# A change to a kernel

A Trainium2 kernel in Tile. Each change is traced through the code before it is run; then its result is given, and at the end why.

## The inputs

From the reference program:

~~~python
kernel_name = 'mk_recurrent_d1_jaxref_r8_9c4b99'
~~~

The reference program's inputs, by name, type and shape:

~~~text
L0_attn_u: float32 [2, 1024, 512]
L0_attn_Lambda_ri: float32 [64, 2]
L0_attn_p_ri: float32 [64, 2]
L0_attn_q_ri: float32 [64, 2]
L0_attn_Vc_ri: float32 [64, 64, 2]
L0_attn_Ct_ri: float32 [1, 64, 2]
L0_attn_Bp: float32 [64, 1]
L0_attn_D: float32 [1]
L0_attn_log_step: float32 [1]
L0_ffn_w1: float32 [1376, 512]
L0_ffn_w3: float32 [1376, 512]
L0_ffn_w2: float32 [512, 1376]
L0_ffn_lora_A1: float32 [16, 512]
L0_ffn_lora_B1: float32 [1376, 16]
L0_ffn_lora_A3: float32 [16, 512]
L0_ffn_lora_B3: float32 [1376, 16]
L0_ffn_lora_A2: float32 [16, 1376]
L0_ffn_lora_B2: float32 [512, 16]
~~~

## The kernel

This version passes the check below. Parts that the changes do not touch are left out, as marked.

~~~python
import heapq
import itertools
import math
from collections import deque
from contextlib import ExitStack
import concourse.bass as bass
import concourse.tile as tile
from concourse import mybir
from concourse.masks import make_identity, make_upper_triangular
from concourse._compat import with_exitstack
F32 = mybir.dt.float32
I32 = mybir.dt.int32
AF = mybir.ActivationFunctionType
ALU = mybir.AluOpType
P = 128
DIM = 512
NDC = DIM // P
NST = 64
HID = 1376
NHC = (HID + P - 1) // P
R = 16
LORA_SCALE = 32.0 / 16.0
EPS = 1e-5
TB = 512
NTT = TB // P
NPAIR = NHC // 2
LAST = 2 * NPAIR
LASTR = HID - LAST * P
HALF = DIM // 2
JW = 2 * P
LSPLIT = 6 * P
A_AT = {1: 0, 2: 1, 3: 6, 4: 2, 5: 3, 6: 4, 7: 5}
B_AT = {1: 0, 2: 1, 3: 2, 4: 6, 5: 3, 6: 4, 7: 5}
PLACES = ((1, 0), (6, 3), (2, 4), (7, 5), (5, 6), (3, 9), (4, 13))
SOON = ((1, 0), (6, 3), (2, 4), (7, 5), (5, 6), (3, 9), (4, 11))
def newton_rsqrt(nc, pool, v, shape):
    y = pool.tile(shape, F32, tag="rs_y", name="rs_y")
    t = pool.tile(shape, F32, tag="rs_t", name="rs_t")
    nc.vector.tensor_scalar(
        y.bitcast(I32), v.bitcast(I32), -0.5, float(0x5F3759DF), ALU.mult, ALU.add
    )
    for _ in range(3):
        nc.vector.tensor_tensor(t, y, y, ALU.mult)
        nc.vector.scalar_tensor_tensor(t, t, -0.5, v, ALU.mult, ALU.mult)
        nc.vector.scalar_tensor_tensor(y, t, 1.5, y, ALU.add, ALU.mult)
    return y
def exp_neg(nc, pool, x, times):
    magic = 1.5 * 2.0**23
    n = pool.tile([P, 1], F32, tag="ex_n", name="ex_n")
    nx = pool.tile([P, 1], F32, tag="ex_x", name="ex_x")
    r = pool.tile([P, 1], F32, tag="ex_r", name="ex_r")
    p = pool.tile([P, 1], F32, tag="ex_p", name="ex_p")
    two_n = pool.tile([P, 1], I32, tag="ex_2n", name="ex_2n")
# ... lines 54 to 74 left out
    out = pool.tile([P, 1], F32, tag="ex_out", name="ex_out")
# ... lines 76 to 101 left out
):
    nc = tc.nc
    NB = x.shape[0] // TB
    NSB = NB // 2
    NJ = TB // JW
# ... lines 107 to 111 left out
    const = ctx.enter_context(tc.tile_pool(name="const", bufs=1))
    dram = ctx.enter_context(
        tc.tile_pool(name="dram", bufs=1, space=bass.MemoryType.DRAM)
    )
    small = ctx.enter_context(tc.tile_pool(name="small", bufs=2))
    psum = ctx.enter_context(
        tc.tile_pool(name="psum", bufs=1, space=bass.MemoryType.PSUM)
    )
    banks = {"x": 2, "y": 2, "w": 2, "aux": 2}
    def bank(tag):
        return psum.tile([P, 512], F32, tag=tag, name=tag, bufs=banks[tag])
    def aux():
        return bank("aux")
    g_dram = dram.tile([NSB * NJ, P, NHC, 2, JW], F32, name="g_dram")
    b12_dram = dram.tile([P, NSB, 2, TB], F32, name="b12_dram")
    i12_dram = dram.tile([P, 3, TB], F32, name="i12_dram")
    UNITS, HOLD = 2 * NSB * NJ, NSB * NJ
    o_dram = dram.tile([HOLD, 2, P, DIM], F32, name="o_dram")
    ident = const.tile([P, P], F32, name="ident")
    tri = const.tile([P, P], F32, name="tri")
    conv = const.tile([P, DIM], F32, name="conv")
    xpool = ctx.enter_context(tc.tile_pool(name="xpool", bufs=1))
    wpool = ctx.enter_context(tc.tile_pool(name="wpool", bufs=2))
    xr = xpool.tile([P, 3, NSB, 2, TB], F32, name="xr")
    tin = ctx.enter_context(ExitStack())
    tinpool = tin.enter_context(tc.tile_pool(name="tinpool", bufs=1, side="right"))
    up = ctx.enter_context(ExitStack())
    upool = up.enter_context(tc.tile_pool(name="upool", bufs=1))
    xt = upool.tile([P, 4, NSB, 2, TB], F32, name="xt")
    t_in = {
        i: tinpool.tile([P, 7, TB], F32, name=f"t_in{i}") for i in (6, 7, 4)
    }
    b12 = [
        upool.tile([P, 2, TB], F32, tag=tag, name=f"b12_{sb}")
        for sb, tag in enumerate(("u3_one", "u3_three"))
    ]
    def value(tag="s"):
        return upool.tile([P, TB], F32, tag=tag, name=tag, bufs={"s": 10, "c": 4}[tag])
    events, now = [], [0.0]
    def at(place, what):
        heapq.heappush(events, (place, next(count), what))
    def after(delay, what):
        at(now[0] + delay, what)
    count = itertools.count()
    def load_x(b):
        room = (None, None, t_in[4], t_in[6])[b]
        tiles = []
        for tt in range(NTT):
            t = value() if room is None else room[:, tt, :]
            nc.sync.dma_start(out=t, in_=x[bass.ds(b * TB + tt * P, P), :])
            tiles.append(t)
        return tiles
    norms, sums_of_x = {}, {}
    def norm_tile(*blocks):
        mv = small.tile([P, len(blocks) * NTT, 2], F32, tag="mv", name="mv")
        for n, b in enumerate(blocks):
            norms[b] = mv[:, n * NTT : (n + 1) * NTT, :]
        return mv
    def norm_stats(b, tiles):
        for tt in tiles:
            stats = small.tile([P, 6], F32, tag="stats", name="stats")
            nc.vector.bn_stats(stats, x_in[b][tt])
            nc.vector.bn_aggr(norms[b][:, tt, :], stats)
    def act_sums(b, tt):
        if tt == 0:
            sums_of_x[b] = small.tile([P, 3, NTT], F32, tag="act_sums", name="act_sums")
        nc.scalar.activation(
            value("c"), x_in[b][tt], AF.Copy, accum_out=sums_of_x[b][:, 0, tt : tt + 1]
        )
    def act_means(b):
        sums = sums_of_x[b]
        nc.gpsimd.tensor_scalar(sums[:, 1, :], sums[:, 0, :], -1.0 / DIM, None, mult)
        nc.gpsimd.tensor_scalar(norms[b][:, :, 0], sums[:, 0, :], 1.0 / DIM, None, mult)
    def act_squares(b, tt):
        one = slice(tt, tt + 1)
        nc.scalar.activation(
            value("c"),
            x_in[b][tt],
            AF.Square,
            bias=sums_of_x[b][:, 1, one],
            accum_out=sums_of_x[b][:, 2, one],
        )
    def act_variances(b):
        nc.gpsimd.tensor_scalar(
            norms[b][:, :, 1], sums_of_x[b][:, 2, :], 1.0 / DIM, None, mult
        )
    def norm_root(mv, *blocks):
        n = len(blocks) * NTT
        veps = small.tile([P, n], F32, tag="veps", name="veps")
        nc.vector.tensor_scalar(veps, mv[:, :, 1], EPS, None, add)
        rstd = newton_rsqrt(nc, small, veps, [P, n])
        shift = small.tile([P, n], F32, tag="shift", name="shift")
        nc.vector.scalar_tensor_tensor(shift, mv[:, :, 0], -1.0, rstd, mult, mult)
        for n, b in enumerate(blocks):
            norms[b] = [t[:, n * NTT : (n + 1) * NTT] for t in (rstd, shift)]
    def normalize(b, on_act=(0, 2)):
        rstd, shift = norms[b]
        for tt, t in enumerate(x_in[b]):
            one = slice(tt, tt + 1)
            if tt in on_act:
                nc.scalar.activation(
                    t, t, AF.Identity, bias=shift[:, one], scale=rstd[:, one]
                )
            else:
                nc.gpsimd.tensor_scalar(t, t, rstd[:, one], shift[:, one], mult, add)
    def transpose(b, tiles, tag="aux"):
        sb, low = divmod(b, 2)
        for tt in tiles:
            ps = bank(tag)
            for dc in range(NDC):
                nc.tensor.transpose(
                    ps[:, dc * P : (dc + 1) * P],
                    x_in[b][tt][:, dc * P : (dc + 1) * P],
                    ident,
                )
            at_ = slice(tt * P, (tt + 1) * P)
            halves = ps.rearrange("p (c k t) -> p c k t", c=2, k=2)
            if low == 0:
                nc.scalar.copy(xr[:, 0:2, sb, :, at_], halves)
            else:
                nc.scalar.copy(b12[sb][:, :, at_], halves[:, 0])
                nc.scalar.copy(xr[:, 2, sb, :, at_], halves[:, 1])
    def outer_token_sum(sb, name):
        b11, b21, b22 = (xr[:, i, sb] for i in range(3))
        t = [xt[:, i, sb] for i in range(4)]
        one, other = {
            1: (b12[sb], b11),
            2: (t[2], b11),
            3: (b22, b12[sb]),
            4: (b21, t[1]),
        }[name]
        nc.vector.tensor_tensor(t[name - 1], one, other, add if name == 2 else sub)
    def spill():
        for sb in range(NSB):
            nc.sync.dma_start(out=b12_dram[:, sb], in_=b12[sb])
        nc.sync.dma_start(out=i12_dram, in_=xr[:, :, 1, 0, :])
    def inner_token_sum(name, raw):
        src, lo, n = (xr, 0, 3) if raw else (xt, 3, 4)
        to = {i: t[:, lo : lo + n, :] for i, t in t_in.items()}
        b11, b21, b12_, b22 = (src[:, :, s, k, :] for s in range(2) for k in range(2))
        if name == 3:
            nc.vector.tensor_tensor(to[7], b22, b12_, sub)
        elif name == 2:
            nc.vector.tensor_tensor(to[6], to[7], b11, add)
        elif name == 4:
            nc.vector.tensor_tensor(to[4], b21, to[6], sub)
        else:
            nc.vector.tensor_tensor(b12_, b12_, b11, sub)
    def token_operand(i, j):
        n = B_AT[i]
        if j in t_in:
            return t_in[j][:, n, :]
        s, k = {1: (0, 0), 2: (0, 1), 5: (1, 0), 3: (1, 1)}[j]
        return (xr[:, n] if n < 3 else xt[:, n - 3])[:, s, k, :]
    lora = {}
    def lora_tiles():
        lora["d"] = const.tile([P, DIM], F32, tag="lo_d", name="lo_d")
        lora["h"] = const.tile([P, LSPLIT], F32, tag="lo_h", name="lo_h")
    def load_lora(srcs, queue, halves):
        for half in halves:
            lo, hi = ((0, LSPLIT), (LSPLIT, HID))[half]
            for i, (d, h) in enumerate(srcs):
                rows = slice(32 * (len(srcs) * half + i), 32 * (len(srcs) * half + i) + R)
                queue.dma_start(out=lora["d"][rows, :], in_=d)
                queue.dma_start(out=lora["h"][rows, : hi - lo], in_=h[:, lo:hi])
    def lora_factors(group, n, lo, width):
        half = int(lo >= LSPLIT)
        rows = slice(32 * (n * half + group), 32 * (n * half + group) + R)
        lo -= half * LSPLIT
        return lora["d"][rows, :], lora["h"][rows, lo : lo + width]
    def lora_product(ps, v, dc, lo, n, start=True):
        d, h = lora_factors(v, 2, lo, n)
        nc.tensor.matmul(
            ps,
            lhsT=d[:, dc * P : (dc + 1) * P],
            rhs=h,
            start=start,
            stop=True,
            skip_group_check=True,
        )
    def merge(to, ps):
        nc.vector.scalar_tensor_tensor(to, ps, LORA_SCALE, to, mult, add)
    def load_pair(c):
        w = wpool.tile([P, 8, 2, 2, P], F32, tag="w", name="w")
        for v, src in enumerate((w1T, w3T)):
            for half in range(2):
                slot = (1, 2, 0, 3)[2 * v + half]
                rows = src[half * HALF : (half + 1) * HALF, 2 * c * P : 2 * (c + 1) * P]
                nc.sync.dma_start(
                    out=w[:, slot].rearrange("p k m h -> p k (m h)"),
                    in_=rows.rearrange("(k p) h -> p k h", p=P),
                )
        return w
    def merge_pair(c, w, half, tag="aux"):
        ps = [bank(tag), bank(tag)]
        for k in range(2):
            for v in range(2):
                n = slice(k * 2 * P, (k + 1) * 2 * P)
                lora_product(ps[v][:, n], v, 2 * half + k, 2 * c * P, 2 * P, k == 0)
        for v in range(2):
            to = w[:, (1, 2, 0, 3)[2 * v + half]].rearrange("p k m h -> p (k m h)")
            after(1.6 + v, lambda to=to, v=v: merge(to, ps[v]))
    def outer_weight_sums(w, names):
        a21, a11, a12, a22, s1, s2, s3, s4_ = (
            w[:, i].rearrange("p k m h -> p (k m h)") for i in range(8)
        )
        sums = {1: (s1, a21, a22, add), 2: (s2, a22, s3, sub), 3: (s3, a11, a21, sub)}
        sums[4] = (s4_, a12, s2, sub)
        for name in names:
            nc.vector.tensor_tensor(*sums[name])
    def inner_weight_sum(w, s, name):
        a11, a12, a21, a22 = (w[:, 1:, k, m, :] for m in range(2) for k in range(2))
        j = {1: 5, 2: 6, 3: 7, 4: 3}[name]
        s[j] = upool.tile([P, 7, P], F32, tag=f"s{j}", name=f"s{j}")
        first, second, op = {
            1: (a21, a22, add),
            2: (s.get(5), a11, sub),
            3: (a11, a21, sub),
            4: (a12, s.get(6), sub),
        }[name]
        nc.vector.tensor_tensor(s[j], first, second, op)
    def weight_operand(w, s, i, j):
        n = A_AT[i]
        if j in (1, 2, 4):
            k, m = {1: (0, 0), 2: (1, 0), 4: (1, 1)}[j]
            return w[:, 1 + n, k, m, :]
        return s[j][:, n, :]
    def load_last():
        both = const.tile([P, 2, 2 * NDC * LASTR], F32, tag="w2b", name="last")
        w, s = (
            both[:, i].rearrange("p (a b h) -> p a b h", a=n, h=LASTR)
            for i, n in enumerate((2, 4))
        )
        for v, src in enumerate((w1T, w3T)):
            nc.sync.dma_start(
                out=w[:, v], in_=src[:, LAST * P :].rearrange("(dc p) h -> p dc h", p=P)
            )
        return w, s
    def lora_last():
        ps = [bank("y"), bank("y")]
        for dc in range(NDC):
            for v in range(2):
                lora_product(
                    ps[v][:, dc * LASTR : (dc + 1) * LASTR], v, dc, LAST * P, LASTR
                )
        return ps
    def merge_last(w, ps, v):
        merge(w[:, v].rearrange("p c h -> p (c h)"), ps[v][:, : NDC * LASTR])
    def last_operands(w, s):
        return [w[:, 0, :2], w[:, 0, 2:], w[:, 1, 2:], *(s[:, i] for i in range(4))]
    def last_sums(w, s):
        a11, a12, a21, a22 = (w[:, v, 2 * k : 2 * k + 2] for v in range(2) for k in range(2))
        nc.gpsimd.tensor_tensor(s[:, 2], a11, a21, sub)
        nc.gpsimd.tensor_tensor(s[:, 1], a22, s[:, 2], sub)
        nc.gpsimd.tensor_tensor(s[:, 0], a21, a22, add)
        nc.gpsimd.tensor_tensor(s[:, 3], a12, s[:, 1], sub)
    w2 = {}
    def load_w2():
        lora_tiles()
        load_lora(((b2T, a2),), nc.sync, (0, 1))
        w2["a"] = wpool.tile([P, 8, DIM], F32, tag="w", name="w2_a")
        w2["b"] = const.tile([P, 3, DIM], F32, tag="w2b", name="w2_b")
        nc.sync.dma_start(
            out=w2["a"], in_=w2T[: 8 * P, :].rearrange("(c p) d -> p c d", p=P)
        )
        nc.sync.dma_start(
            out=w2["b"][:, :2], in_=w2T[8 * P : LAST * P, :].rearrange("(c p) d -> p c d", p=P)
        )
        nc.sync.dma_start(out=w2["b"][:LASTR, 2], in_=w2T[LAST * P :, :])
    def w2_chunk(fc):
        return w2["a"][:, fc] if fc < 8 else w2["b"][: P if fc < LAST else LASTR, fc - 8]
    def merge_down(*chunks):
        made = []
        for fc in chunks:
            rows = P if fc < LAST else LASTR
            ps = aux()[:rows, :]
            d, h = lora_factors(0, 1, fc * P, rows)
            nc.tensor.matmul(ps, lhsT=h, rhs=d, start=True, stop=True)
            made.append((w2_chunk(fc), ps))
        for n, m in enumerate(made):
            after(1.6 + n, lambda m=m: merge(*m))
    s4 = {}
    def s4_tile(shape, name):
        return work.tile(shape, F32, name=name, bufs=1)
    def s4_loads():
        par = s4["par"] = s4_tile([P, 10], "par")
        nc.sync.dma_start(out=par, in_=s4_par)
        vc = s4["vc"] = s4_tile([NST, 2, 2, NST], "vc")
        for half in range(2):
            nc.sync.dma_start(out=vc[:, :, half, :], in_=vcT)
        bp_sb = s4["bp"] = s4_tile([NST, 1], "bp_sb")
        nc.sync.dma_start(out=bp_sb, in_=bp)
# ... lines 404 to 410 left out
    def pause(n):
        for _ in range(n):
            yield
    def s4_room():
        return room["w"][:, 5 * DIM :]
    def s4_resolvent():
# ... lines 417 to 420 left out
        den = const.tile([P, DIM], F32, tag="lo_d", name="den")
# ... lines 422 to 443 left out
        for c in range(2):
            nc.tensor.matmul(
                pb[:, c : c + 1],
                lhsT=s4["vc"][:, c, :, :].rearrange("m h n -> m (h n)"),
                rhs=s4["bp"],
                start=True,
                stop=True,
            )
        yield from pause(3)
# ... lines 453 to 479 left out
    def s4_roots():
        hcol = s4["hcol"]
        edft = s4["edft"] = s4_room().rearrange("p (a c j) -> p a c j", a=3, c=NDC)
        nc.sync.dma_start(out=edft[:, :2], in_=dft)
        ps = aux()
        for lc in range(NDC):
            nc.tensor.matmul(
                ps[:, lc * 8 : (lc + 1) * 8],
                lhsT=s4["res"][:, lc * P : (lc + 1) * P],
                rhs=s4["wv"].rearrange("p v c -> p (v c)"),
                start=True,
                stop=True,
            )
        yield from pause(3)
        k = s4_tile([P, NDC, 8], "k")
        nc.vector.tensor_copy(k.rearrange("p c v -> p (c v)"), ps[:, : NDC * 8])
        yield
        k00r, k00i, k01r, k01i, k10r, k10i, k11r, k11i = (k[:, :, i] for i in range(8))
        cos, sin, cos_l, sin_l = (hcol[:, i, :] for i in range(4))
        def op(name, a, b, o):
            t = s4_tile([P, NDC], name)
            nc.vector.tensor_tensor(t, a, b, o)
            yield
            return t
# ... lines 504 to 509 left out
        ni = yield from op("ni", k10i, cos, mul)
        d2 = yield from op("d2", (yield from op("t0", dr, dr, mul)), (yield from op("t1", di, di, mul)), add)
        nc.vector.reciprocal(d2, d2)
        yield
# ... lines 514 to 526 left out
        for lc in range(NDC):
            e_r, e_i = edft[:, 0, lc, :], edft[:, 1, lc, :]
            a_r, a_i = ar[:, lc : lc + 1], ai[:, lc : lc + 1]
            for i, (f, g, o) in enumerate(((a_i, a_r, add), (a_r, a_i, sub))):
                tz = s4_tile([P, P], "tz")
                nc.vector.tensor_scalar(tz, e_i, f, None, mul)
# ... lines 533 to 537 left out
    def s4_matrix():
# ... lines 539 to 542 left out
        im = lambda lc, sign: ((sign, zr, 1, lc), (sign, zi, 0, lc))
        for n, terms in enumerate((re(0), re(2), (*re(1), *re(3)), (*im(1, 1), *im(3, 0)))):
            for sign, ps in enumerate(banks_):
                mine = [t for t in terms if t[0] == sign]
                for i, (_, z, e, lc) in enumerate(mine):
                    nc.tensor.matmul(
                        ps[:, n * P : (n + 1) * P],
                        lhsT=z[:, lc, :],
                        rhs=edft[:, e, lc, :],
                        start=i == 0,
                        stop=i == len(mine) - 1,
                    )
            yield
        yield from pause(3)
        plus, minus = banks_
        f = s4["res"]
        nc.vector.tensor_copy(f, minus)
        yield
        nc.vector.tensor_tensor(f, plus, f, sub)
        yield
        nc.vector.tensor_tensor(conv[:, :P], f[:, :P], f[:, P : 2 * P], add)
        yield
        nc.vector.tensor_tensor(conv[:, P : 2 * P], f[:, :P], f[:, P : 2 * P], sub)
        yield
        nc.vector.tensor_tensor(conv[:, 2 * P :], conv[:, : 2 * P], f[:, 2 * P :], sub)
        yield
        nc.vector.tensor_tensor(conv[:, : 2 * P], conv[:, : 2 * P], f[:, 2 * P :], add)
        yield
        nc.vector.tensor_tensor(conv[:, :P], conv[:, :P], tri, mult)
        yield
        nc.vector.scalar_tensor_tensor(
            conv[:, :P], ident, s4["par"][:, 9:10], conv[:, :P], mult, add
        )
        yield
    def product(ps, pairs, first):
        for i, (lhsT, rhs) in enumerate(pairs):
            nc.tensor.matmul(
                ps,
                lhsT=lhsT,
                rhs=rhs,
                start=first and i == 0,
                stop=i == len(pairs) - 1,
                skip_group_check=True,
            )
    class Chain:
        def __init__(self, pairs, rows, keep, got, late=0):
            self.pairs, self.rows, self.keep, self.got = pairs, rows, keep, got
            self.late = late
        def snapshot(self, o):
            t = self.keep(o)[: self.rows, :]
            nc.scalar.copy(t, self.x)
            return t
        def total(self, o, t):
            nc.vector.tensor_tensor(t, t, self.y, add)
            self.got(o, t)
        def step(self, i):
            rows = self.rows
            if i == 1:
                self.x = bank("x")[:rows, :]
            elif i == 7:
                self.y = bank("y")[:rows, :]
            to = self.w if i == 2 else self.y if i in (7, 4) else self.x
            product(to, self.pairs(i), i in (1, 7))
            if i == 1:
                self.w = bank("w")[:rows, :]
                nc.scalar.copy(self.w, self.x)
            elif i == 2:
                after(1.2 + self.late, lambda: self.got(11, self.w))
            elif i == 6:
                self.s2 = self.snapshot(21)
            elif i == 5:
                s4_ = self.snapshot(22)
                after(2.1 + self.late, lambda: self.total(22, s4_))
            elif i == 3:
                after(1.2 + self.late, lambda: self.got(12, self.x))
            elif i == 4:
                after(1.2 + self.late, lambda: self.total(21, self.s2))
    def store_g(g, rows, chunk, sb, low):
        nc.sync.dma_start(
            out=g_dram[sb * NJ : (sb + 1) * NJ, :rows, chunk, low, :].rearrange(
                "j p t -> p j t"
            ),
            in_=g.rearrange("p (j t) -> p j t", j=NJ),
        )
    class Gate:
        def __init__(self, rows, chunk, sb):
            self.rows, self.chunk, self.sb, self.c = rows, chunk, sb, {}
        def put(self, o, c, src=None):
            if o < 20:
                after(1.4, lambda: self.silu(o, c, src))
            else:
                self.c[o] = c
                self.pair_up()
        def silu(self, o, c, src):
            nc.scalar.activation(c, c if src is None else src, AF.Silu)
            self.c[o] = c
            self.pair_up()
        def pair_up(self):
            for low, (one, three) in enumerate(((11, 21), (12, 22))):
                if one in self.c and three in self.c:
                    g, act = self.c.pop(three), self.c.pop(one)
                    nc.gpsimd.tensor_tensor(g, act, g, mult)
                    store_g(g, self.rows, self.chunk, self.sb, low)
    def last_chain(ab, sb):
        a, gate = ab, Gate(LASTR, LAST, sb)
        def pairs(i):
            n = B_AT[i]
            b = xr[:, n, sb] if n < 3 else xt[:, n - 3, sb]
            return [(a[A_AT[i]][:, k, :], b[:, k, :]) for k in range(2)]
        def got(o, c):
            if o < 20:
                gate.put(o, value("c")[:LASTR, :], c)
            else:
                gate.put(o, c)
        return Chain(pairs, LASTR, lambda o: value(), got, 1)
    def pair_chains(c, w, s, order):
        st = {}
        def at(name, o):
            key, n = (name + "_one", o - 11) if o < 20 else (name + "_three", o - 21)
            if key not in st:
                st[key] = upool.tile(
                    [P, 2, TB], F32, tag=key, name=key, bufs=2 if key == "ua_three" else 1
                )
            return st[key][:, n, :]
        def plus(o, to, a, b):
            (nc.vector if o < 20 else nc.gpsimd).tensor_tensor(to, a, b, add)
        def chain(j):
            gate = (
                Gate(P, 2 * c + (j in (5, 4)), int(j in (5, 3))) if j in (2, 5, 3, 4) else None
            )
            early3 = j == 3 and order.index(3) < order.index(5)
            if early3:
                st["early3"] = (gate, {})
            def pairs(i):
                return [(weight_operand(w, s, i, j), token_operand(i, j))]
            def keep(o):
                if j == 1 or j == 7 and o > 20:
                    return at("ua" if j == 1 else "u3", o)
                return value()
            def got(o, m):
                ua = at("ua", o)
                if j == 1:
                    if o < 20:
                        nc.scalar.copy(ua, m)
                elif j == 6:
                    plus(o, ua, ua, m)
                elif j == 7:
                    plus(o, at("u3", o), ua, m)
                elif early3:
                    held = st["early3"][1]
                    held[o] = m
                    if o < 20:
                        held[o] = value("c")
                        nc.scalar.copy(held[o], m)
                else:
                    if j == 5:
                        plus(o, ua, ua, m)
                    t = value("c") if o < 20 else m
                    plus(o, t, ua if j in (2, 3) else at("u3", o), m)
                    gate.put(o, t)
                    if j == 5 and "early3" in st:
                        g3, held = st["early3"]
                        plus(o, held[o], held[o], ua)
                        g3.put(o, held[o])
            return Chain(pairs, P, keep, got)
        return [chain(j) for j in order]
    def conv_product(lhs, sb, tok, tag):
        y = bank(tag)
        for sc in range(NDC):
            nc.tensor.matmul(
                y[:, sc * P :],
                lhsT=lhs[sc // 2][:, sb, sc % 2, tok],
                rhs=conv[:, : DIM - sc * P],
                start=(sc == 0),
                stop=(sc == NDC - 1),
            )
        return y
    def add_chain(n, ch, places=PLACES):
        made = []
        def step(i):
            if not made:
                made.append(ch())
            made[0].step(i)
        for i, p in places:
            at(7 * n + p, lambda i=i: step(i))
    x_in = {0: load_x(0)}
    warm = const.tile([P, 1], F32, name="warm")
    nc.gpsimd.memset(warm, 0.0)
    make_identity(nc, ident)
    lora_tiles()
    factors = (a1, b1T), (a3, b3T)
    load_lora(factors, nc.scalar, (1,))
    nc.scalar.activation(warm, warm, AF.Silu)
    load_lora(factors, nc.scalar, (0,))
    x_in[1] = load_x(1)
    make_upper_triangular(nc, tri, 1.0, diag=True)
    w_last, s_last = load_last()
    w_pair, s_pair = {0: load_pair(0)}, {c: {} for c in range(NPAIR)}
    x_in[2], x_in[3] = load_x(2), load_x(3)
    w_pair[1] = load_pair(1)
    for ps in (bank("w"), bank("w")):
        for n in range(12):
            nc.tensor.matmul(
                ps[:, n % 4 * P : (n % 4 + 1) * P],
                lhsT=ident,
                rhs=ident,
                start=n == 0,
                stop=True,
                skip_group_check=True,
            )
    ps_last = lora_last()
    mv = norm_tile(0)
    norm_stats(0, range(NTT))
    norm_root(mv, 0)
    normalize(0)
    transpose(0, range(NTT))
    mv = norm_tile(1)
    norm_stats(1, range(2))
    merge_last(w_last, ps_last, 0)
    norm_stats(1, range(2, NTT))
    norm_root(mv, 1)
    merge_last(w_last, ps_last, 1)
    mv_late = norm_tile(2, 3)
    ab_last = last_operands(w_last, s_last)
    def pair_chain(c, n):
        def make():
            if c not in pairs_made:
                pairs_made[c] = pair_chains(c, w_pair[c], s_pair[c], orders[c])
            return pairs_made[c][n]
        return make
    pairs_made, orders = {}, {}
    for c in range(NPAIR):
        orders[c] = (1, 2, 6, 7, 5, 3, 4)
    orders[0] = (1, 2, 3, 6, 7, 5, 4)
    orders[NPAIR - 1] = (1, 2, 6, 7, 4, 5, 3)
    soon = dict(SOON)
    add_chain(
        0,
        lambda: last_chain(ab_last, 0),
        ((1, -11), (2, -8), (7, -0.4), (6, 1.6), (5, 5.6), (3, 8.6), (4, 11.6)),
    )
    add_chain(
        0,
        pair_chain(0, 0),
        ((1, -2.8), (2, -1.8), (7, 3.6), (6, 4.6), (5, 7.6), (3, 10.6), (4, 13.6)),
    )
    add_chain(0, pair_chain(0, 1), ((1, 12.5), (2, 15), (6, 16), (7, 17), (5, 19), (3, 22.5), (4, 24.5)))
    add_chain(3, lambda: last_chain(ab_last, 1), SOON)
    for n in range(2, 7):
        add_chain(n + 2, pair_chain(0, n), SOON if n < 6 else PLACES)
    for c in range(1, NPAIR):
        for n in range(7):
            hurry = (c, n) in ((NPAIR - 2, 6), (NPAIR - 1, 4))
            add_chain(2 + 7 * c + n, pair_chain(c, n), SOON if hurry else PLACES)
    at(-10, lambda: normalize(1))
    at(-9.9, lambda: last_sums(w_last, s_last))
    at(-9, lambda: merge_pair(0, w_pair[0], 0))
    at(-3.8, lambda: merge_pair(0, w_pair[0], 1))
    for i in range(2):
        at(-6 + i, lambda i=i: transpose(1, range(2 * i, 2 * i + 2), "y"))
    for n, name in enumerate((3, 2, 1)):
        at((-1.9, -1.5, -1)[n], lambda name=name: outer_token_sum(0, name))
        at(-0.6 + 0.3 * n, lambda name=name: outer_weight_sums(w_pair[0], (name,)))
    at(0.4, lambda: outer_token_sum(0, 4))
    at(0.8, lambda: outer_weight_sums(w_pair[0], (4,)))
    for tt in range(NTT):
        at(-6 + 0.8 * tt, lambda tt=tt: norm_stats(2, (tt,)))
        at(-1.4 + 0.1 * tt, lambda tt=tt: act_sums(3, tt))
        at(-0.3 + 0.1 * tt, lambda tt=tt: act_squares(3, tt))
    at(-0.9, lambda: act_means(3))
    at(0.2, lambda: act_variances(3))
    at(9.5, lambda: norm_root(mv_late, 2, 3))
    for b in (2, 3):
        at(9.7 + 0.7 * b, lambda b=b: normalize(b))
        for i in range(2):
            at(9.1 + 2.5 * b + i, lambda b=b, i=i: transpose(b, range(2 * i, 2 * i + 2)))
    for n, name in enumerate((3, 2, 1, 4)):
        at(19.4 + 0.5 * n, lambda name=name: outer_token_sum(1, name))
    at(21.4, spill)
    for name, when in ((1, 15.8), (2, 17), (4, 18.6), (3, 33.3)):
        at(when, lambda name=name: inner_weight_sum(w_pair[0], s_pair[0], name))
    for name, raw, when in (
        (3, True, 22),
        (3, False, 23),
        (2, True, 25.2),
        (2, False, 27.4),
        (1, True, 37.6),
        (1, False, 39.4),
        (4, True, 43),
        (4, False, 45),
    ):
        at(when, lambda name=name, raw=raw: inner_token_sum(name, raw))
    for c in range(NPAIR):
        t0 = 14 + 49 * c
        def ready(j):
            n = orders[c].index(j)
            return 7 * (n + (2 if c == 0 and n > 1 else 0)) + (0 if c == 0 else t0) + 13.3
        if c + 1 < NPAIR:
            nx = c + 1
            def step(what, *args, nx=nx):
                return lambda: what(nx, w_pair[nx], *args)
            if c > 0:
                at(t0 + 7.5, lambda nx=nx: w_pair.update({nx: load_pair(nx)}))
            t1 = t0 + (24 if c == 0 else 16)
            for half in range(2):
                at(18.4 + 2 * half if c == 0 else t1 + 5 * half, step(merge_pair, half))
            for n, name in enumerate((3, 2, 1, 4)):
                at(
                    t1 + 8.5 + 1.5 * n,
                    lambda nx=nx, name=name: outer_weight_sums(w_pair[nx], (name,)),
                )
            for name, when in (
                (3, ready(7)),
                (1, ready(5)),
                (2, ready(5) + 1),
                (4, max(ready(3), ready(5) + 2)),
            ):
                at(
                    when,
                    lambda nx=nx, name=name: inner_weight_sum(w_pair[nx], s_pair[nx], name),
                )
        else:
            at(t0 + 5, load_w2)
            for n in range(6):
                two = (n, n + 6)[: 2 if n < 5 else 1]
                at(t0 + 16.5 + 2 * n, lambda two=two: merge_down(*two))
    g_in, room = {}, {}
    def flat(t):
        return t.rearrange("p a t -> p (a t)")
    def load_g(grp, chunks):
        if grp % 2 == 0:
            g_in[grp] = [
                t[:, : n * DIM].rearrange("p (c m t) -> p c m t", c=n, m=2)
                for t, n in ((flat(t_in[7]), 6), (room.get("w"), NHC - 6))
                if t is not None
            ]
        elif grp not in g_in:
            g = work.tile([P, NHC, 2, JW], F32, tag="g2", name="g2", bufs=1)
            g_in[grp] = [g[:, :6], g[:, 6:]]
        for lo in chunks:
            rows, hi = (P, lo + 2) if lo < LAST else (LASTR, NHC)
            piece = g_in[grp][lo // 6]
            lo_, hi_ = lo % 6, lo % 6 + hi - lo
            nc.sync.dma_start(out=piece[:rows, lo_:hi_], in_=g_dram[grp, :rows, lo:hi])
    def group_piece(grp, i, sums):
        p, n = g_in[grp][i], (3, 2)[i]
        a11, a12, a21, a22 = (
            p[:, k : k + 2 * n - 1 : 2, m] for m in range(2) for k in range(2)
        )
        s2, s3, s4_ = (sums[:, j] for j in range(3))
        parts = [
            lambda t=t, op=op: nc.vector.tensor_tensor(*t, op)
            for t, op in (
                ((s3, a11, a21), sub),
                ((s2, a22, s3), sub),
                ((a21, a21, a22), add),
                ((s4_, a12, s2), sub),
            )
        ]
        return (a11, a12, a22, a21, s2, s3, s4_), parts
    def operands(grp, pieces):
        return [*zip(*pieces), g_in[grp][1][:LASTR, LAST - 6]]
    def second_tokens():
        b12 = flat(t_in[4])[:, 3 * DIM - HALF : 7 * DIM - HALF].rearrange(
            "p (s k t) -> p s k t", s=NSB, k=2
        )
        nc.sync.dma_start(out=b12, in_=b12_dram)
        room["b12"] = b12
    def second_weights():
        pieces = ((w2["a"], 0, 4), (w2["b"], 4, 1))
        b11, b21, b12, b22 = (
            [
                t[:, k : k + 2 * m - 1 : 2, n * HALF : (n + 1) * HALF]
                for t, _, m in pieces
            ]
            for n in range(2)
            for k in range(2)
        )
        t2, t3, t4 = (
            t.rearrange("p (c d) -> p c d", d=HALF)
            for t in (
                flat(t_in[6])[:, : 5 * HALF],
                flat(t_in[6])[:, 5 * HALF : 10 * HALF],
                flat(t_in[4])[:, : 5 * HALF],
            )
        )
        cut = [[t[:, lo : lo + m] for _, lo, m in pieces] for t in (t2, t3, t4)]
        t3_, t2_, t1_, t4_ = (
            [lambda abc=abc, op=op: nc.vector.tensor_tensor(*abc, op) for abc in zip(*of)]
            for *of, op in (
                (cut[1], b22, b12, sub),
                (cut[0], cut[1], b11, add),
                (b12, b12, b11, sub),
                (cut[2], b21, cut[0], sub),
            )
        )
        for n, part in enumerate((t3_[0], t2_[0], t3_[1], t2_[1])):
            after(2.5 * n, part)
        second["t"] = t1_ + t4_
        wl = [w2_chunk(LAST)[:, n * HALF : (n + 1) * HALF] for n in range(2)]
        wld = flat(t_in[6])[:LASTR, 10 * HALF : 11 * HALF]
        after(10, lambda: nc.vector.tensor_tensor(wld, wl[0], wl[1], sub))
        room["b"] = [
            [w2_chunk(k + 2 * c)[:, n * HALF : (n + 1) * HALF] for c in range(NPAIR)]
            for n in range(2)
            for k in range(2)
        ]
        room["t"] = [room["b"][2], *([t[:, c] for c in range(NPAIR)] for t in (t2, t3, t4))]
        room["wl"] = [*wl, wld]
    def second_g():
        room["w"] = wpool.tile([P, 8 * DIM], F32, tag="w", name="room")
        room["zi"] = flat(t_in[7])[:, 6 * DIM :]
        load_g(0, [LAST, 6])
    second = {}
    t0 = 14 + 49 * (NPAIR - 1)
    at(t0 + 29.5, second_weights)
    at(t0 + 34.5, lambda: load_g(0, [0, 2, 4]))
    at(t0 + 39.5, second_g)
    at(t0 + 42.5, lambda: load_g(0, [8]))
    while events:
        now[0], _, what = heapq.heappop(events)
        what()
    nc.sync.dma_start(out=xr[:, :, 1, 0, :], in_=i12_dram)
    up.close()
    work = ctx.enter_context(tc.tile_pool(name="work2", bufs=2, reuse_waits="tile"))
    b11, b21, _, b22 = room["b"]
    tw, (wl0, wl1, wld) = room["t"], room["wl"]
    s4_work = itertools.chain.from_iterable(
        f() for f in (s4_resolvent, s4_roots, s4_matrix)
    )
    def silu(to, src):
        nc.scalar.activation(to, src, AF.Silu)
    class Place:
        def __init__(self, u):
            self.u, (grp, j) = u, divmod(u, 2)
            self.sb, jj = divmod(grp, NJ)
            tt = jj * (JW // P) + j
            self.tok, self.cut = slice(tt * P, (tt + 1) * P), slice(j * P, (j + 1) * P)
            self.rows = [bass.ds((2 * self.sb + h) * TB + tt * P, P) for h in range(2)]
        def load_in(self):
            self.xin = [
                work.tile([P, DIM], F32, tag="xin", name="xin", bufs=4) for _ in range(2)
            ]
            for h in range(2):
                nc.sync.dma_start(out=self.xin[h], in_=x[self.rows[h], :])
        def gates(self):
            self.o = [
                work.tile([P, DIM], F32, tag="o", name="o", bufs=8) for _ in range(2)
            ]
        def conv(self, h, tag):
            return conv_product(lhs[h], self.sb, self.tok, tag)
        def set_aside(self, h):
            nc.sync.dma_start(out=o_dram[self.u, h], in_=self.o[h])
        def take_back(self):
            self.gates()
            for h in range(2):
                nc.sync.dma_start(out=self.o[h], in_=o_dram[self.u, h])
        def result(self, h, y, cols=slice(0, DIM), last=False):
            o = self.o[h][:, cols]
            nc.vector.tensor_tensor(o, o, y[:, cols], mult)
            (nc.vector if last else nc.gpsimd).tensor_tensor(o, o, self.xin[h][:, cols], add)
            nc.sync.dma_start(out=out[self.rows[h], cols], in_=o)
    def unit(u, read, held=None):
        a11, a12, a22, s1, s2, s3, s4_, gl = read
        pl = Place(u)
        cut, last = pl.cut, u == UNITS - 1
        xb, wb, yb = (bank(tag)[:, :HALF] for tag in ("x", "w", "y"))
        pl.gates()
        o0, o1 = pl.o
        if u >= HOLD:
            pl.load_in()
        lo, hi = slice(0, HALF), slice(HALF, DIM)
        def mul(ps, a, b, start=False, more=()):
            chunks = [t[:, c, cut] for t in a for c in range(t.shape[1])]
            product(ps, list(zip(chunks, b)) + list(more), start)
        def snapshot(name):
            t = work.tile([P, HALF], F32, tag=name, name=name, bufs=2)
            nc.scalar.copy(t, xb)
            return t
        mul(xb, a11, b11, True)
        z1 = snapshot("z1")
        yield
        mul(wb, a12, b21, True, [(gl[:, 0, cut], wl0)])
        nc.vector.tensor_tensor(o0[:, lo], z1, wb, add)
        if held:
            held.result(0, held.conv(0, "aux"))
        yield
        mul(xb, s2, tw[1])
        z2 = snapshot("z2")
        silu(o0[:, lo], o0[:, lo])
        if held:
            held.result(1, held.conv(1, "aux"))
        yield
        mul(yb, s3, tw[2], True, [(gl[:, 1, cut], wl1)])
        yield
        mul(xb, s1, tw[0])
        z4 = snapshot("z4")
        nc.vector.tensor_tensor(o1[:, hi], z4, yb, add)
        p3 = xb, s4_, b22, False, [(gl[:, 0, cut], wl1)]
        p4 = yb, a22, tw[3], False, [(gl[:, 1, cut], wld)]
        if last:
            silu(o1[:, hi], o1[:, hi])
            y = [pl.conv(0, "aux"), pl.conv(1, "aux")]
            pl.result(1, y[1], hi)
            pl.result(0, y[0], lo)
            yield
            mul(*p4)
            nc.vector.tensor_tensor(o1[:, lo], z2, yb, add)
            silu(o1[:, lo], o1[:, lo])
# ... lines 1052 to 1054 left out
            silu(o0[:, hi], xb)
            pl.result(0, y[0], hi, True)
            return
        y0 = pl.conv(0, "aux") if u >= HOLD else None
# ... lines 1059 to 1074 left out
    def sums_room():
        return work.tile([P, 3, NPAIR, JW], F32, tag="s2", name="s2", bufs=2)
    def following(grp):
        sums = sums_room()
        two = [
            group_piece(grp, i, sums[:, :, c]) for i, c in enumerate((slice(3), slice(3, NPAIR)))
        ]
        return operands(grp, [t[0] for t in two]), two[0][1] + two[1][1]
    def run(units, parts=(), s4_steps=0, s4_from=0):
        units, parts = deque(units), deque(parts)
        for n in itertools.count():
            while units and next(units[0], units) is units:
                units.popleft()
            if not units:
# ... lines 1089 to 1098 left out
    read = operands(0, [t[0] for t in two])
# ... lines 1100 to 1107 left out
    for u in range(2, UNITS):
        grp, j = divmod(u, 2)
        ahead = grp + 1 < UNITS // 2
        if u == 2:
            second_tokens()
            lhs = [[xr[:, 0], xr[:, 1]], [room["b12"], xr[:, 2]]]
        if u + 1 >= HOLD and u + 1 < UNITS:
            held[u + 1] = Place(u + 1 - HOLD)
            held[u + 1].take_back()
# ... lines 1117 to 1122 left out
        more = ()
        if ahead and j == 1:
            after_, more = following(grp + 1)
        run([unit(u, read, held.get(u))], more, 8 if u < HOLD else 0)
# ... lines 1127 to 1129 left out
_OUT = ((2, 1024, 512), "float32")
def _tables():
    import numpy as np
    lp, lc, j = np.arange(P)[:, None], np.arange(NDC)[None, :], np.arange(P)
    l = 4 * lp + lc
    cos, sin = np.cos(np.pi * l / DIM), np.sin(np.pi * l / DIM)
    turn = 2.0 * np.pi * (l[:, :, None] * j % DIM) / DIM
    return {
        "half_row": np.concatenate([cos.T.ravel(), sin.T.ravel()])[None, :].astype(np.float32),
        "half_col": np.stack([cos, sin, cos / DIM, sin / DIM], axis=1).astype(np.float32),
        "dft": np.stack([np.cos(turn), np.sin(turn)], axis=1).astype(np.float32),
    }
def kernel(**inputs):
# ... lines 1143 to 1145 left out
    def attn(name):
        return np.asarray(inputs["L0_attn_" + name])
    def ffn(name):
        return np.asarray(inputs["L0_ffn_" + name])
# ... lines 1150 to 1175 left out
    }
    nc = bacc.Bacc("TRN2", target_bir_lowering=False, num_devices=1)
    arrays, args = {}, []
    for name, a in given.items():
        a = np.ascontiguousarray(a)
        arrays[f"in_{name}_dram"] = a
        args.append(
            nc.dram_tensor(
# ... lines 1184 to 1187 left out
    res = nc.dram_tensor(
# ... lines 1189 to 1195 left out
~~~

## The check

Each version is built for the chip and then run in the instruction-level simulator with its race detector on. The run must end, and the outputs must be finite and agree with the reference within bounds. A version can fail by a data race, a semaphore race, a deadlock, NaN or inf, wrong values, a read of memory that it has not written, or a refusal by the build. The simulator fills memory that was never written with NaN and refuses most reads of bytes that still belong to an earlier tile. Tile gives a tile its slot at its first write; tiles of one tag take their slots in the order in which the code first writes them, while other ready work may be reordered; a deadlock over slots is found when the kernel is built.

## Change 1, to the kernel above

~~~diff
--- before.py
+++ after.py
@@ -740,22 +740,28 @@
     w_pair, s_pair = {0: load_pair(0)}, {c: {} for c in range(NPAIR)}
     x_in[2], x_in[3] = load_x(2), load_x(3)
     w_pair[1] = load_pair(1)
-    for ps in (bank("w"), bank("w")):
-        for n in range(12):
+    def keep_warm(n, first=False):
+        ps = bank("w")
+        for i in range(n):
             nc.tensor.matmul(
-                ps[:, n % 4 * P : (n % 4 + 1) * P],
+                ps[:, i % 4 * P : (i % 4 + 1) * P],
                 lhsT=ident,
                 rhs=ident,
-                start=n == 0,
+                start=first and i == 0,
                 stop=True,
                 skip_group_check=True,
             )
+    for _ in range(2):
+        keep_warm(12, True)
     ps_last = lora_last()
     mv = norm_tile(0)
     norm_stats(0, range(NTT))
     norm_root(mv, 0)
     normalize(0)
-    transpose(0, range(NTT))
+    for i in range(2):
+        keep_warm((5, 2)[i])
+        transpose(0, range(2 * i, 2 * i + 2))
+    keep_warm(4)
     mv = norm_tile(1)
     norm_stats(1, range(2))
     merge_last(w_last, ps_last, 0)
@@ -779,14 +785,14 @@
     add_chain(
         0,
         lambda: last_chain(ab_last, 0),
-        ((1, -11), (2, -8), (7, -0.4), (6, 1.6), (5, 5.6), (3, 8.6), (4, 11.6)),
+        ((1, -11), (2, -8), (7, -2), (6, 1.6), (5, 5.6), (3, 8.6), (4, 11.6)),
     )
     add_chain(
         0,
         pair_chain(0, 0),
-        ((1, -2.8), (2, -1.8), (7, 3.6), (6, 4.6), (5, 7.6), (3, 10.6), (4, 13.6)),
+        ((1, -4), (2, -1.8), (7, 3.6), (6, 4.6), (5, 7.6), (3, 10.6), (4, 13.6)),
     )
-    add_chain(0, pair_chain(0, 1), ((1, 12.5), (2, 15), (6, 16), (7, 17), (5, 19), (3, 22.5), (4, 24.5)))
+    add_chain(0, pair_chain(0, 1), ((1, 12.5), (2, 14.1), (6, 15), (7, 16), (5, 19), (3, 22.5), (4, 24.5)))
     add_chain(3, lambda: last_chain(ab_last, 1), SOON)
     for n in range(2, 7):
         add_chain(n + 2, pair_chain(0, n), SOON if n < 6 else PLACES)
@@ -801,7 +807,7 @@
     for i in range(2):
         at(-6 + i, lambda i=i: transpose(1, range(2 * i, 2 * i + 2), "y"))
     for n, name in enumerate((3, 2, 1)):
-        at((-1.9, -1.5, -1)[n], lambda name=name: outer_token_sum(0, name))
+        at((-2.3, -1.5, -1)[n], lambda name=name: outer_token_sum(0, name))
         at(-0.6 + 0.3 * n, lambda name=name: outer_weight_sums(w_pair[0], (name,)))
     at(0.4, lambda: outer_token_sum(0, 4))
     at(0.8, lambda: outer_weight_sums(w_pair[0], (4,)))
@@ -811,25 +817,26 @@
         at(-0.3 + 0.1 * tt, lambda tt=tt: act_squares(3, tt))
     at(-0.9, lambda: act_means(3))
     at(0.2, lambda: act_variances(3))
-    at(9.5, lambda: norm_root(mv_late, 2, 3))
-    for b in (2, 3):
-        at(9.7 + 0.7 * b, lambda b=b: normalize(b))
-        for i in range(2):
-            at(9.1 + 2.5 * b + i, lambda b=b, i=i: transpose(b, range(2 * i, 2 * i + 2)))
-    for n, name in enumerate((3, 2, 1, 4)):
-        at(19.4 + 0.5 * n, lambda name=name: outer_token_sum(1, name))
-    at(21.4, spill)
-    for name, when in ((1, 15.8), (2, 17), (4, 18.6), (3, 33.3)):
+    at(6.9, lambda: norm_root(mv_late, 2, 3))
+    at(7.3, lambda: normalize(2))
+    at(7.4, lambda: normalize(3, (0,)))
+    for n, place in enumerate((12.1, 12.8, 13.7, 14.4)):
+        b, i = divmod(n, 2)
+        at(place, lambda b=b, i=i: transpose(2 + b, range(2 * i, 2 * i + 2)))
+    for name, when in ((3, 15.7), (2, 15.9), (1, 17.3), (4, 18.4)):
+        at(when, lambda name=name: outer_token_sum(1, name))
+    at(19.4, spill)
+    for name, when in ((1, 12.7), (2, 13.4), (4, 14), (3, 33.3)):
         at(when, lambda name=name: inner_weight_sum(w_pair[0], s_pair[0], name))
     for name, raw, when in (
-        (3, True, 22),
-        (3, False, 23),
-        (2, True, 25.2),
-        (2, False, 27.4),
-        (1, True, 37.6),
-        (1, False, 39.4),
-        (4, True, 43),
-        (4, False, 45),
+        (3, True, 20.3),
+        (3, False, 21.5),
+        (2, True, 23.4),
+        (2, False, 25.4),
+        (1, True, 35.6),
+        (1, False, 38.2),
+        (4, True, 40.6),
+        (4, False, 43),
     ):
         at(when, lambda name=name, raw=raw: inner_token_sum(name, raw))
     for c in range(NPAIR):
@@ -845,10 +852,10 @@
                 at(t0 + 7.5, lambda nx=nx: w_pair.update({nx: load_pair(nx)}))
             t1 = t0 + (24 if c == 0 else 16)
             for half in range(2):
-                at(18.4 + 2 * half if c == 0 else t1 + 5 * half, step(merge_pair, half))
+                at(5.7 + 3.2 * half if c == 0 else t1 + 5 * half, step(merge_pair, half))
             for n, name in enumerate((3, 2, 1, 4)):
                 at(
-                    t1 + 8.5 + 1.5 * n,
+                    14.5 + 0.2 * n if c == 0 else t1 + 8.5 + 1.5 * n,
                     lambda nx=nx, name=name: outer_weight_sums(w_pair[nx], (name,)),
                 )
             for name, when in (
~~~

### Trace

1. Hunks in diff order.
- Hunk 1: the warm-up becomes `keep_warm(n, first)`, taking `bank("w")` (PSUM tag w, 2 slots). Two calls with `first=True`, then three new calls (5, 2, 4 matmuls) with `start=False` throughout, around a split `transpose(0, ...)`.
- Hunk 2: `last_chain(0)` step 7 moves -0.4 to -2; `pair_chain(0,0)` step 1 moves -2.8 to -4; `pair_chain(0,1)` steps 2, 6, 7 move to 14.1, 15, 16. Touches `w_pair[0]`, `xr`, `xt`, banks x, y, w.
- Hunk 3: `outer_token_sum(0, 3)` moves -1.9 to -2.3 (`xt[:, 2, 0]`).
- Hunk 4: norm, transposes of blocks 2 and 3, token sums of sb 1, `spill`, the inner weight sums 1, 2 and 4 of pair 0 and the inner token sums move earlier; `normalize(3, (0,))` puts tiles 1 to 3 on GpSimd.
- Hunk 5: `merge_pair(1)` moves to 5.7 and 8.9; `outer_weight_sums(w_pair[1])` to 14.5 to 15.1.

2. The events run in order of place, so place order is program order, and Tile draws its dependencies from program order. A read placed before its writer reads the older content.

3. `keep_warm`. Tiles 1 and 2 of tag w take both slots and write 512 columns each. Tiles 3, 4, 5 reuse slots after PE-only users, so no wait cycle forms. Their matmuls have `start=False`. The Trainium skill, page "PSUM — Partial Sum Buffer", states that such a matmul adds where the written-bit is set. Tiles 1 and 2 leave all bits set, so tile 3 adds onto bytes an earlier tile wrote. The values are finite identities and nothing reads them. Whether the simulator counts that add as a read of an earlier tile's bytes, the Trainium skill does not say. This stays open as a possible G.

4. Do the bits still suit the chains? `nc.scalar.copy(self.w, self.x)` seeds w and step 2 runs without start, so it needs set bits. The last start in each w bank is followed by writes to columns 0 to 511 on 128 partitions (i = 0..11 covers all four blocks). The added matmuls clear nothing, so the seed still accumulates.

5. `last_chain(0)` step 7 at -2. `B_AT[7] = 5` reads `xt[:, 2, 0]`, written by `outer_token_sum(0, 3)`, now at -2.3. That sum reads `xr[:, 2, 0]` and `b12[0]`, from `transpose(1)` at -6 and -5. `A_AT[7] = 5` selects `s[:, 2]`, written by `last_sums` at -9.9. The order -5, -2.3, -2 closes it.

6. `pair_chain(0,0)` step 1 at -4, j = 1. `A_AT[1] = 0`, so `weight_operand` returns `w[:, 1, 0, 0, :]`. Slot 1 is `(1, 2, 0, 3)[0]`, that is v = 0, half = 0. `merge_pair(0, w, 0)` at -9 merges slot 1 at -9 + 1.6 = -7.4 and slot 0 at -6.4. The step stands before `merge_pair(0, .., 1)` at -3.8, but that writes slots 2 and 3 only. Tokens are `xr[:, 0, 0, 0, :]` from `transpose(0)`. Step 2 at -1.8 reads slot 2, merged at -2.2. Both reads follow their merges.

7. x and w slots. x takes tile 1 at -11 and tile 2 at -4. w takes chain tiles at -11 and -4; the first is released by the silu at -8 + 2.2 + 1.4 = -4.4. The third x tile at 12.5 comes after tile 1's last read, the silu at 8.6 + 2.2 + 1.4 = 12.2. Each release precedes the next first write.

8. `pair_chain(0,1)`, j = 2: weights `w[:, 1+n, 1, 0]`, tokens at s = 0, all written by 0.8. Step 7 at 16 takes a y slot. `last_chain(0)` frees its y at `total(21)`, 11.6 + 2.2 = 13.8. `got(11)` at 15.3 reads `ua_one`, written at -0.6. Step 6 at 15 snapshots x before step 5 at 19, so the chain order 1, 6, 5, 3 holds.

9. Blocks 2 and 3. `norm_root` at 6.9 reads means and variances written by 0.2. Normalize at 7.3 and 7.4 precedes the transposes at 12.1 to 14.4. The GpSimd branch reads SBUF operands only, which is legal. Transposes give `divmod(n, 2)` = (0,0), (0,1), (1,0), (1,1): all eight tiles. Token sums: name 3 at 15.7, name 2 (reads t[2]) at 15.9, name 1 at 17.3, name 4 (reads t[1]) at 18.4. `last_chain(1)` starts at 21, after all of them.

10. `spill` at 19.4 reads `b12` and `xr[:, :, 1, 0, :]`; the in-place overwrite comes at 35.6. The `u3_one` and `u3_three` slots are freed well before chain j = 7.

11. Inner weight sums of pair 0: s5 at 12.7, s6 (reads s5) at 13.4, s3 (reads s6) at 14. They read `w_pair[0][:, 1:]`, complete at 0.8, and are the first tiles of their tags.

12. Inner token sums against readers. Order (1, 2, 3, 6, 7, 5, 4) starts at 28 (j=3), 35 (6), 42 (7), 49 (5), 56 (4). `t_in[7]` is written at 20.3 and 21.5, `t_in[6]` at 23.4 and 25.4 after block 3's transposes at 14.4, `t_in[4]` at 40.6 and 43. Name 1 overwrites `[s=1, k=0]` in place at 35.6 and 38.2. Its readers of the old value include name 3 (earlier), `spill` at 19.4 and `last_chain(1)`, whose steps fall at 21, 24, 25, 26, 27, 30 and 32. j = 3 reads `[1, 1]`, untouched. 32 precedes 35.6, so the old value is read in time.

13. Pair 1. `merge_pair` at 5.7 merges at 7.3 and 8.3; at 8.9 it merges at 10.5 and 11.5. Both aux slots are free: the earlier aux tiles are released at -1.2, the first pair at 8.3 before 8.9, the second at 11.5 before the transpose at 12.1. The lora tiles are loaded at the start. Outer sums run 3, 2, 1, 4 at 14.5 to 15.1, after 11.5, with s3 before s2 before s4.

14. Value slots. Tag s (10 slots): eight x tiles are released by -5; the new order adds only snapshots, each released by its gate. Tag c tiles are taken after events that already release earlier ones in program order. No new tag or larger tile appears, so space is unchanged. The left-out parts of run, unit and the s4 functions are not decided by printed lines and are not touched by the diff.

15. Weighing. Every moved read in steps 5 to 13 follows its writer in place order, and every slot is released before its next first write. The tightest moved read is step 7 at -2, closed by `at((-2.3, -1.5, -1)[n], ...)`. The riskiest new access is the start-less `keep_warm` matmul into a reused w bank; nothing reads its result, and `keep_warm(12, True)` leaves finite data and set bits under it. A refusal there as a stale read is possible but not shown by the printed lines. The forecast is a pass, with G as the next most likely result.

Verdict before the run: it passes the check (chance of passing: 66 in 100).

### Result

The version read memory that it had not written, or went out of bounds.

~~~text
RuntimeError: Attempt to read data for psum tensor w_221 (id: 5) accessed memory that's potentially conflicting with
  - w_152 (line 122, id: 1)
~~~

## Trying a fix

Step 3 left this open. `w_221` is a later `keep_warm` tile: its matmul without start adds onto bytes of `w_152`, made by line 122, `bank`. Each tile must start its own bank, yet write all four blocks, since a start clears bits that the seed of `self.w` needs.

~~~diff
--- before.py
+++ after.py
@@ -741,5 +741,5 @@
     x_in[2], x_in[3] = load_x(2), load_x(3)
     w_pair[1] = load_pair(1)
-    def keep_warm(n, first=False):
+    def keep_warm(n):
         ps = bank("w")
         for i in range(n):
@@ -748,10 +748,10 @@
                 lhsT=ident,
                 rhs=ident,
-                start=first and i == 0,
+                start=i == 0,
                 stop=True,
                 skip_group_check=True,
             )
     for _ in range(2):
-        keep_warm(12, True)
+        keep_warm(12)
     ps_last = lora_last()
     mv = norm_tile(0)
@@ -760,5 +760,5 @@
     normalize(0)
     for i in range(2):
-        keep_warm((5, 2)[i])
+        keep_warm((5, 4)[i])
         transpose(0, range(2 * i, 2 * i + 2))
     keep_warm(4)
~~~

Each warm tile now clears its bank's bits first, so its first four matmuls overwrite and no sum reaches an earlier tile. Counts 12, 5, 4 and 4 all cover 512 columns, so every bit is set again before the chains seed `self.w`. With 2 matmuls, columns 256 to 511 would lose their seed. No tile or slot is added. The moved places could still hide a second fault, but their order holds on recount, so a pass is likely. Chance of passing: 86 in 100.

The patched version passed the check.

The pass confirms the cause: started warm tiles remove the add across tiles, so the patch cures the fault (not run on a chip). It gives up the start-less warm-up and raises the second count from 2 to 4, which no run tested alone. "Each tile must start its own bank" is too strong: keeping the first two warm tiles and letting one of them serve the later calls would also end the cross-tile add. "Write all four blocks" is too strong as well: only the last warm tile in each bank must leave the bits of all four set.

## Why change 1 failed

The check's description refuses a read of bytes that still belong to an earlier tile, and the message confirms that the accumulation inside PSUM counts as one. The Trainium skill, page "PSUM — Partial Sum Buffer", gives TensorE no read access to PSUM, so the read in the message can only be the add where the bit is set. Before the change, `start=n == 0` protected each warm tile. Only the checker objects: the sums are finite, nothing reads them, and no bit is cleared (chip not run).

The trace in hindsight. Step 3 reached the fault: "tile 3 adds onto bytes an earlier tile wrote". It then left open whether the add counts as a read, although an add uses the old value and the check's description refuses such a read.

Step 15 took harmless data for an accepted access: "nothing reads its result, and `keep_warm(12, True)` leaves finite data and set bits under it". Set bits are what turn the matmul into an add. Its claim that a refusal is "not shown by the printed lines" was false: `ps = bank("w")` with `first=False` shows a new tile whose first access accumulates before it has written anything. Its "tightest moved read" is also wrong, though nothing turns on it: step 7 stands 0.3 after its writer, while `outer_token_sum(1, 2)` at 15.9 reads what name 3 wrote at 15.7.

Step 4 holds for the failing version. The patched version keeps the moved places of the change.

To carry over. When a change adds matmuls without `start` into a newly taken PSUM tile, check that the same tile wrote those columns first. If it did not, and the bits there are still set by an earlier tile, the check refuses the add as a stale read even when nothing uses the result.
